# A change to a kernel

A Trainium2 kernel in raw Bass. Each change is traced through the code before it is run; then its result is given, and at the end why.

## The inputs

From the reference program:

~~~python
kernel_name = 'mk_flamingo_gated_d2_seqx_r8_c5c51d'
~~~

The reference program's inputs, by name, type and shape:

~~~text
x: float32 [128, 64, 128]
ctx_1024: float32 [128, 64, 128]
mask_1x1xSxS2_ik0: int32 [1, 1, 64, 64]
g_xattn: float32 [2]
g_ffn: float32 [2]
L0_xattn_Wq: float32 [128, 128]
L0_xattn_bq: float32 [128]
L0_xattn_Wk: float32 [128, 128]
L0_xattn_bk: float32 [128]
L0_xattn_Wv: float32 [128, 128]
L0_xattn_bv: float32 [128]
L0_xattn_Wo: float32 [128, 128]
L0_xattn_bo: float32 [128]
L0_ffn_gate_w: float32 [128, 4]
L0_ffn_gate_b: float32 [4]
L0_ffn_dp_w1: float32 [128, 64]
L0_ffn_dp_b1: float32 [64]
L0_ffn_dp_w2: float32 [64, 1]
L0_ffn_dp_b2: float32 [1]
L0_ffn_ew1: float32 [4, 128, 256]
L0_ffn_eb1: float32 [4, 256]
L0_ffn_ew2: float32 [4, 256, 128]
L0_ffn_eb2: float32 [4, 128]
L1_xattn_Wq: float32 [128, 128]
L1_xattn_bq: float32 [128]
L1_xattn_Wk: float32 [128, 128]
L1_xattn_bk: float32 [128]
L1_xattn_Wv: float32 [128, 128]
L1_xattn_bv: float32 [128]
L1_xattn_Wo: float32 [128, 128]
L1_xattn_bo: float32 [128]
L1_ffn_w1: float32 [512, 128]
L1_ffn_conv_w: float32 [512, 1, 3]
L1_ffn_conv_b: float32 [512]
L1_ffn_w2: float32 [128, 512]
~~~

## The kernel

This version passes the check below. Parts that the changes do not touch are left out, as marked.

~~~python
import math
import concourse.bass as bass
from concourse import mybir
from contextlib import ExitStack
F32 = mybir.dt.float32
BF16 = mybir.dt.bfloat16
F32R = mybir.dt.float32r
I32 = mybir.dt.int32
ALU = mybir.AluOpType
ACT = mybir.ActivationFunctionType
AX = mybir.AxisListType
P = 128
B, S, D = 128, 64, 128
H, HD = 16, 8
BT = P // S
T = B // BT
NPAIR = H // 2
JH, RH = 4, 4
SW = JH * S
PT, FRONT, OV, PT2 = 4, 5, 6, 7
E, HE = 4, 256
EC = E * HE // P
DPH = 64
G = 4
NG = T // G
GW = E + DPH
F = 512
FC = F // P
TAPS = 3
VW = HD + 1
LN_EPS = 1e-5
Q_EPS = 1e-5
SCALE = 1.0 / math.sqrt(HD)
NEG = 1e30
ROUND = 1.5 * 2.0 ** 23
C_ID, C_ONE, C_J, C_H, C_TIE, C_THR, C_POW, C_RND, C_EPS, C_NEG, C_ID2, C_NRND = \
    0, 128, 256, 264, 266, 282, 285, 286, 287, 288, 289, 417
C_ALL = 418
def build(nc, a, out):
    with ExitStack() as ctx:
        def sb(name, shape, dt=F32):
            return ctx.enter_context(nc.sbuf_tensor(name, shape, dt))
        def sem(name):
            return ctx.enter_context(nc.semaphore(name))
# ... lines 45 to 51 stand in the diff
        ones = const[:, C_ONE:C_ONE + P]
        ident16 = sb("ident16", [P, P], BF16)
        x_all = sb("x_all", [P, T * D])
        tg = sb("tg", [P, 4])
        graw = sb("graw", [P, 4])
        w_t = sb("w_t", [P, 2, 4, P])
        b_col = sb("b_col", [P, 2, 3])
        bo_row = sb("bo_row", [P, 2, P])
        w_v = w_t[:, :, 2, :].rearrange("p l (h w) -> p l h w", h=2)
        neg_mask = sb("neg_mask", [P, S], BF16)
        m_int = sb("m_int", [P, S], I32)
        m_keep = sb("m_keep", [P, S])
        gate_w = sb("gate_w", [P, GW])
        gate_b = sb("gate_b", [P, GW])
        dp_w2 = sb("dp_w2", [P, DPH])
        dp_b2 = sb("dp_b2", [P, 1])
        thr = sb("thr", [P, E - 1])
        ew1 = sb("ew1", [P, E, HE])
        eb1 = sb("eb1", [P, EC])
        ew2 = sb("ew2", [P, EC, P])
        eb2 = sb("eb2", [P, E * P])
        f_w1 = sb("f_w1", [P, F])
        f_w2 = sb("f_w2", [P, FC, D])
        f_cw = sb("f_cw", [P, TAPS, F])
        f_cb = sb("f_cb", [P, F])
        f_wk_hi = sb("f_wk_hi", [P, TAPS, F], F32R)
        f_wk_lo = sb("f_wk_lo", [P, TAPS, F], F32R)
        f_w2t = sb("f_w2t", [P, FC, D], BF16)
        f_s = sb("f_s", [P, 8])
        ln_st = sb("ln_st", [P, 2, 6])
        ln_mv = sb("ln_mv", [P, 4, G, 2])
        ln_ve = sb("ln_ve", [P, G])
        ln_nm = sb("ln_nm", [P, G])
        ln_rs = sb("ln_rs", [P, T])
        ln_nr = sb("ln_nr", [P, T])
        xn = sb("xn", [P, 2, D])
        a_st = sb("a_st", [P, 2, 6])
        a_mv = sb("a_mv", [P, 2, G, 2])
        a_ve = sb("a_ve", [P, G])
        a_nm = sb("a_nm", [P, G])
        a_rs = sb("a_rs", [P, G])
        a_nr = sb("a_nr", [P, G])
        a_xn = sb("a_xn", [P, G, D])
        ctx_t = sb("ctx_t", [P, 2, G * P])
        xn_t = sb("xn_t", [P, G * P])
        k_sb = sb("k_sb", [P, G * P])
        q_sb = sb("q_sb", [P, 2, G * P])
        kj = sb("kj", [P, 2, JH, G * P])
        vb = sb("vb", [P, 2, G * BT * NPAIR, 2, VW])
        smax = sb("smax", [P, H])
# ... lines 102 to 109 stand in the diff
        m_nm = sb("m_nm", [P, 2, G])
        m_rs = sb("m_rs", [P, 2, G])
        m_nr = sb("m_nr", [P, 2, G])
        m_xn = sb("m_xn", [P, G, D])
        mxt = sb("mxt", [P, G * P])
        mx_hi = sb("mx_hi", [P, 2, G * P], F32R)
        mx_lo = sb("mx_lo", [P, 2, G * P], F32R)
        ew1_hi = sb("ew1_hi", [P, EC, P], F32R)
        ew1_lo = sb("ew1_lo", [P, EC, P], F32R)
        hid_b = sb("hid_b", [P, EC, G * P])
        hid = [sb("hid_a", [P, EC, G * P]), hid_b]
        gl = sb("gl", [P, G, GW])
        gj = sb("gj", [P, G, DPH])
        gz = sb("gz", [P, G])
        gk = sb("gk", [P, G])
        gs3 = sb("gs3", [P, G, E - 1])
        gm = sb("gm", [P, G])
        gls = sb("gls", [P, G, E])
        ge = sb("ge", [P, G, E])
        g_gt = sb("g_gt", [P, G, E, E])
        g_eq = sb("g_eq", [P, G, E, E])
        g_rank = sb("g_rank", [P, G, E])
        g_sel = sb("g_sel", [P, G, E])
        g_ew = sb("g_ew", [P, G, E])
        g_sum = sb("g_sum", [P, G])
        g_rs = sb("g_rs", [P, G])
        gwt = sb("gwt", [P, 2, G, E])
        eb_t = sb("eb_t", [P, 2, E, P])
        eb_acc = sb("eb_acc", [P, 2, P])
        eb_sum = sb("eb_sum", [P, P])
# ... lines 140 to 148 left out
        zeros = sb("zeros", [P, 2, BT])
        tap_hi = sb("tap_hi", [P, 2, S + 2, BT], F32R)
        tap_lo = sb("tap_lo", [P, 2, S + 2, BT], F32R)
# ... lines 152 to 157 left out
        names = """const_in w0_in w1_in b_in bo_in moe_w_in ffn_w_in g_in mask_in
# ... lines 159 to 163 left out
            p_tr p_copied pv_mm rden_done o_norm o_tr o_copied wo_mm bo_added x_attn
# ... lines 165 to 176 left out
        def wait(eng, name, value):
            if isinstance(value, int) and value <= 0:
                return
            eng.wait_ge(s[name], value)
# ... lines 181 to 184 left out
        def lead_in(step, first, last, T=T, mod=2):
            for t in range(first, last + 1):
                step(t, t % mod, lambda k: 0 <= t + k < T)
        def run_tiles(eng, step, lead, lag, lo=2, T=T, first=None, before=(), mod=2):
# ... lines 189 to 194 left out
            straight(-lead if first is None else first, lo)
# ... lines 196 to 210 left out
        def ln_group(pool, g):
            def stat(out, a, b, op):
                pool.tensor_tensor(out, a, b, op).then_inc(s["ln_ready"], 1)
            def all_tiles(c):
                return const[:, c:c + 1].to_broadcast([P, G])
            tiles = slice(G * g, G * (g + 1))
# ... lines 217 to 219 left out
            stat(ln_nm[:], ln_mv[:, g % 4, :, 0], all_tiles(C_NEG), ALU.mult)
# ... lines 221 to 223 left out
            stat(ln_nr[:, tiles], ln_nm[:], ln_rs[:, tiles], ALU.mult)
# ... lines 225 to 233 left out
        def shifted(taps, par, k):
            return taps[:, par, k:k + S, :].rearrange("p s b -> p (s b)")
# ... lines 236 to 250 left out
        def _(sp):
# ... lines 252 to 268 left out
            def later_weights():
                load(w_t[:, 1, :, :], a["w_attn"][1], "w1_in")
# ... lines 271 to 287 left out
            load(w_t[:, 0, :, :], a["w_attn"][0], "w0_in")
# ... lines 289 to 313 left out
        def _(pool):
            pool.memset(zeros[:], 0.0).then_inc(s["zero_set"], 1)
            pool.wait_ge(s["const_in"], 16)
            def group_rstd(n, gp):
                def stat(out, a, b, op):
                    pool.tensor_tensor(out, a, b, op).then_inc(s["a_ready"], 1)
                def all_tiles(c):
                    return const[:, c:c + 1].to_broadcast([P, G])
                wait(pool, "a_mean", n + G)
                stat(a_ve[:], a_mv[:, gp, :, 1], all_tiles(C_EPS), ALU.add)
                stat(a_nm[:], a_mv[:, gp, :, 0], all_tiles(C_NEG), ALU.mult)
# ... lines 325 to 328 left out
                stat(a_nr[:], a_nm[:], a_rs[:], ALU.mult)
            def normalise_pair(n, t, j):
                wait(pool, "a_ready", n + 4)
                wait(pool, "xn_tr", n)
                g = slice(2 * j, 2 * j + 2)
                def per_tile(v):
                    return v[:, g].unsqueeze(2).to_broadcast([P, 2, D])
                xs = x_all[:, bass.ds((t + 2 * j) * D, 2 * D)].rearrange("p (g d) -> p g d", d=D)
                pool.tensor_tensor(a_xn[:, g, :], xs, per_tile(a_rs), ALU.mult).then_inc(s["a_scaled"], G // 2)
                wait(pool, "a_scaled", n + 2 * j + 2 - G)
                pool.tensor_tensor(a_xn[:, g, :], a_xn[:, g, :], per_tile(a_nr), ALU.add).then_inc(s["a_xn_ready"], G // 2)
            def expand_k(gp, h):
                pool.tensor_scalar(kj[:, gp, h, :], k_sb[:], const[:, C_J + h:C_J + h + 1], 0.0,
                                   ALU.mult, ALU.add).then_inc(s["kj_ready"], 1)
# ... lines 343 to 348 left out
            def split_ctx(L, n, gp):
# ... lines 350 to 353 left out
                pool.tensor_scalar(ctx_hi, ctx_t[:, gp, :], const[:, C_ONE:C_ONE + 1], 0.0, ALU.mult, ALU.add)\
# ... lines 355 to 363 left out
            def split_qk_weights(L):
                pool.wait_ge(s["w_hi_done"], L + 1)
                pool.tensor_tensor(w_lo, w_t[:, L, 0:2, :], w_hi, ALU.subtract).then_inc(s["w_lo_done"], 1)
# ... lines 367 to 394 left out
            def experts(u, par, has):
# ... lines 396 to 409 left out
                if has(3):
# ... lines 411 to 413 left out
                    def all_tiles(c):
                        return const[:, c:c + 1].to_broadcast([P, G])
# ... lines 416 to 418 left out
                    step(m_nm[:, 1 - par, :], m_mv[:, 1 - par, :, 0], all_tiles(C_NEG), ALU.mult)
# ... lines 420 to 422 left out
                    step(m_nr[:, 1 - par, :], m_nm[:, 1 - par, :], m_rs[:, 1 - par, :], ALU.mult)
# ... lines 424 to 428 left out
            def normalise_group(g, gp):
# ... lines 430 to 432 left out
                def per_tile(v):
                    return v[:, gp, :].unsqueeze(2).to_broadcast([P, G, D])
                xs = x_all[:, G * g * D:G * (g + 1) * D].rearrange("p (g d) -> p g d", d=D)
                pool.tensor_tensor(m_xn[:], xs, per_tile(m_rs), ALU.mult).then_inc(s["m_scaled"], 1)
                pool.wait_ge(s["m_scaled"], g + 1)
                pool.tensor_tensor(m_xn[:], m_xn[:], per_tile(m_nr), ALU.add).then_inc(s["m_xn_ready"], G)
            def split_weights(half):
                pool.wait_ge(s["ew1_hi_done"], half + 1)
                c = slice(half * EC // 2, (half + 1) * EC // 2)
                e = slice(half * E // 2, (half + 1) * E // 2)
# ... lines 443 to 445 left out
            def ternary(w, i):
                k = TERN_DVE + 3 * i
                pool.wait_ge(s["tern"], k)
                pool.tensor_scalar(w, w, f_s[:, 4 + i:5 + i], ROUND, ALU.mult, ALU.add).then_inc(s["tern"], 1)
# ... lines 450 to 453 left out
            def tap_scales():
                pool.wait_ge(s["tern"], 1)
                pool.tensor_scalar(f_cw[:], f_cw[:], f_s[:, 2:3], 0.0, ALU.mult, ALU.add).then_inc(s["cw_scaled"], 1)
            def tap_weights(tap):
# ... lines 458 to 460 left out
                pool.tensor_tensor(f_tap[:, tap, :], f_w1[:], f_cw[:, tap, :], ALU.mult).then_inc(s["tap_ready"], 1)
# ... lines 462 to 479 left out
            def ffn(t, par, has):
# ... lines 481 to 486 left out
                if has(-2):
# ... lines 488 to 491 left out
                    pool.tensor_scalar(q2[:, par, :], hact[:, par, :], sc_q[:, o, 1:2], ROUND, ALU.mult, ALU.add)\
                        .then_inc(s["q2_ready"], 1)
                if has(2):
                    in_registers(pool, t + 3)
                    pool.wait_ge(s["const_in"], 16)
                    wait(pool, "q1_done", t + 3)
                    pool.tensor_scalar(xdq[:, par, :], q1[:], -ROUND, sc_i[:, o, 0:1], ALU.add, ALU.mult)\
                        .then_inc(s["xq_ready"], 1)
                if t in (2, 4, 8):
                    ln_group(pool, {2: NG - 3, 4: NG - 2, 8: NG - 1}[t])
                if t >= 2 and has(4):
                    wait(pool, "ln_ready", LN_STEPS * ((t + 4) // G + 1))
                    wait(pool, "q1_done", t + 3)
                    wait(pool, "xn_ready", t + 4)
                    pool.tensor_scalar(xn[:, par, :], x_tile(t + 4), ln_rs[:, t + 4:t + 5], ln_nr[:, t + 4:t + 5],
                                       ALU.mult, ALU.add).then_inc(s["xn_ready"], 1)
            tap_lower()
            lead_in(ffn, -2, T + 1)
        @block.scalar
        def _(act):
            act.wait_ge(s["zero_set"], 1)
            act.activation(tg[:], zeros[:].rearrange("p a b -> p (a b)"), ACT.Tanh).then_inc(s["tanh_done"], 1)
            def scale_wo(L):
                act.wait_ge(s["w0_in" if L == 0 else "w1_in"], 16)
                act.activation(w_t[:, L, 3, :], w_t[:, L, 3, :], ACT.Copy, scale=tg[:, L:L + 1])\
                    .then_inc(s["wo_scaled"], 1)
            def exponentials(n, p, half):
                wait(act, "sub_done", 2 * n + half + 1)
                v = prob[:, p, half * 512:(half + 1) * 512]
                act.activation(v, v, ACT.Exp, scale=SCALE).then_inc(s["exp_done"], 1)
            def copy_p(n, half):
                wait(act, "pv_mm", n)
                wait(act, "p_tr", 2 * n + half + 1)
                act.activation(prob_t[:, 4 * half:4 * half + 4, :].rearrange("p i q -> p (i q)"),
# ... lines 526 to 533 stand in the diff
            def split_qk_weights(L):
                act.wait_ge(s["w0_in" if L == 0 else "w1_in"], 16)
                act.activation(w_hi, w_t[:, L, 0:2, :], ACT.Copy).then_inc(s["w_hi_done"], 1)
            def copy_xn(src, parts=False):
                if parts:
                    act.activation(xn_hi, src, ACT.Copy)
                act.activation(xn_t[:], src, ACT.Copy).then_inc(s["xn_copied"], G)
            def copy_k(L, src):
                act.activation(k_sb[:], src, ACT.Identity, bias=b_col[:, L, 1:2]).then_inc(s["k_ready"], G)
            def copy_q(L, gp, src):
                act.activation(q_sb[:, gp, :].rearrange("p (g b s) -> p g b s", g=G, b=BT),
                               src.rearrange("p (g s b) -> p g b s", g=G, b=BT),
                               ACT.Identity, bias=b_col[:, L, 0:1])\
                    .then_inc(s["q_ready"], G)
            def copy_v(gp, src):
                for h in range(2):
                    p = slice(h * S, (h + 1) * S)
                    act.activation(vb[p, gp, :, h, 0:HD], src[p].rearrange("p (g v) -> p g v", v=HD), ACT.Copy)\
                        .then_inc(s["v_ready"], G // 2)
            def attention(L, beside=()):
                beside = dict(beside)
                def step(t, k, has):
                    n = L * T + t
                    j, gpar, par = k % G, k // G, k % 2
                    if has(-3):
                        copy_o(L, n - 3)
                    if has(-1):
                        copy_p(n - 1, 0)
                        copy_p(n - 1, 1)
                    if has(0):
# ... lines 564 to 647 left out
            def split_weights(half):
                act.wait_ge(s["moe_w_in"], 16 * MOE_LOADS)
                c = slice(half * EC // 2, (half + 1) * EC // 2)
                e = slice(half * E // 2, (half + 1) * E // 2)
# ... lines 652 to 672 left out
            def first_groups():
# ... lines 674 to 683 left out
                copy_q(0, 0, bank[PT2])
# ... lines 685 to 691 left out
                copy_v(0, bank[OV])
# ... lines 693 to 731 left out
            def clear_edges():
                act.wait_ge(s["zero_set"], 1)
                for tap in (tap_hi, tap_lo):
                    for par in range(2):
                        act.activation(tap[:, par, 0:S + 2:S + 1, :], zeros[:], ACT.Copy).then_inc(s["edges_set"], 1)
# ... lines 737 to 764 left out
            attention1_tail()
            lead_in(ffn, 2, T + 4)
        @block.vector
        def _(dve):
            def first_stats(u):
                dve.wait_ge(x_in[u], 16)
                for j in range(G):
                    dve.bn_stats(m_st[:, u, j, :], x_tile(G * u + j)).then_inc(s["a_ln"], 1)
                dve.wait_ge(s["a_ln"], G * (u + 1))
                for j in range(G):
                    dve.bn_aggr(a_mv[:, u, j, :], m_st[:, u, j, :]).then_inc(s["a_mean"], 1)
            first_stats(0)
            dve.memset(vb[:].rearrange("p a g h v -> p (a g h v)"), 0.0).then_inc(s["vb_set"], 1)
            first_stats(1)
            dve.wait_ge(s["const_in"], 16)
            dve.tensor_copy(ident16[:], const[:, C_ID2:C_ID2 + P]).then_inc(s["ident16_done"], 1)
            dve.wait_ge(s["vb_set"], 1)
            dve.wait_ge(s["k_ready"], G)
            for h in range(JH):
                dve.tensor_scalar(kj[:, 0, h, :], k_sb[:], const[:, C_J + h:C_J + h + 1], None, ALU.mult)\
                    .then_inc(s["kj_ready"], 1)
            for par in range(2):
                dve.tensor_copy(vb[:, par, :, :, HD],
                                const[:, C_H:C_H + 2].unsqueeze(1).to_broadcast([P, G * BT * NPAIR, 2]))\
                    .then_inc(s["vb_set"], 1)
            def scale_bo(L):
                dve.tensor_scalar(bo_row[:, L, :], bo_row[:, L, :], tg[:, L:L + 1], None, ALU.mult)\
                    .then_inc(s["setup_v"], 1)
            def masks():
                dve.wait_ge(s["mask_in"], 16)
# ... lines 795 to 814 stand in the diff
                    n = L * T + t
                    j, gpar, par = k % G, k // G, k % 2
                    if has(12):
                        if L == 1:
                            wait(dve, "y_v", E * (t + 13))
                        elif j == 0:
                            dve.wait_ge(x_in[1 - gpar], group_loads(t + 12, 1 - gpar))
                        wait(dve, "a_mean", n + 12)
                        if j == 0:
                            wait(dve, "a_ready", n + 12 - G)
                        dve.bn_stats(a_st[:, par, :], x_tile(t + 12)).then_inc(s["a_ln"], 1)
                        wait(dve, "a_ln", n + 13)
                    if L == 1 and has(-5):
                        ln_stats(dve, t - 5)
                    if has(0):
                        wait(dve, "scores_mm", n + 1)
                        wait(dve, "sub_done", 2 * n)
                        dve.tensor_reduce(smax[:].rearrange("p (r h) -> p r h", r=RH), sc, AX.X, ALU.max).then_inc(s["smax_done"], 1)
                    if has(12):
                        dve.bn_aggr(a_mv[:, 1 - gpar, j, :], a_st[:, par, :]).then_inc(s["a_mean"], 1)
                    if L == 1 and has(-5):
                        ln_mean_ready(dve, t - 5)
                        ln_mean(dve, t - 5)
                    if has(0):
                        wait(dve, "smax_done", n + 1)
                        wait(dve, "p_tr", 2 * (n - 1))
                        for half in range(2):
                            g = slice(2 * half, 2 * half + 2)
                            m = smax[:, half * 8:half * 8 + 8].rearrange("p (r h) -> p r h", r=2)
                            dve.tensor_tensor(
                                prob[:, par, half * 512:(half + 1) * 512].rearrange("p (r h k) -> p r h k", r=2, k=S),
                                sc[:, g], m.unsqueeze(3).to_broadcast([P, 2, JH, S]), ALU.subtract)\
# ... lines 847 to 849 left out
                    if has(-4):
                        residual(n - 4, t - 4)
# ... lines 852 to 856 left out
            def per_tile(v, n):
                return v[:].unsqueeze(2).to_broadcast([P, G, n])
            lg = gl[:, :, 0:E]
            def gate_logits(u):
                wait(dve, "gate_mm", u + 1)
                wait(dve, "gate_done", u)
                gate(dve.tensor_tensor(gl[:], bank[FRONT][:, 0:G * GW].rearrange("p (g w) -> p g w", g=G),
                                       gate_b[:].unsqueeze(1).to_broadcast([P, G, GW]), ALU.add))
                after(u, 1)
                gate(dve.scalar_tensor_tensor(out=gj[:], in0=gl[:, :, E:GW], scalar=0.0,
                                              in1=dp_w2[:].unsqueeze(1).to_broadcast([P, G, DPH]),
                                              op0=ALU.max, op1=ALU.mult))
            def gate_compare(u):
                gate(dve.tensor_reduce(gm[:], lg, AX.X, ALU.max))
                l_row = lg.unsqueeze(2).to_broadcast([P, G, E, E])
                l_col = lg.unsqueeze(3).to_broadcast([P, G, E, E])
# ... lines 873 to 877 left out
            def gate_ties(u):
                after(u, 5)
                eq = g_eq[:].rearrange("p g e f -> p g (e f)")
                tie = const[:, C_TIE:C_TIE + E * E].unsqueeze(1).to_broadcast([P, G, E * E])
                gate(dve.tensor_tensor(eq, eq, tie, ALU.mult))
# ... lines 883 to 886 left out
                gate(dve.tensor_tensor(gs3[:], thr[:].unsqueeze(1).to_broadcast([P, G, E - 1]),
# ... lines 888 to 896 left out
            def gate_weigh(u):
                after(u, 13)
                wait(dve, "exp_gate", u + 1)
                gate(dve.tensor_tensor(g_ew[:], g_sel[:], ge[:], ALU.mult))
# ... lines 901 to 903 left out
            def gate_reciprocal(u):
                after(u, 15)
                gate(dve.reciprocal(g_rs[:], g_sum[:]))
            def gate_weights(u, par):
# ... lines 908 to 910 left out
                dve.scalar_tensor_tensor(out=gwt[:, par, :, :], in0=g_ew[:], scalar=tg[:, 2:3],
                                         in1=per_tile(g_rs, E), op0=ALU.mult, op1=ALU.mult)\
# ... lines 913 to 919 left out
            def combine(g, gp, j, e):
# ... lines 921 to 927 left out
                dve.scalar_tensor_tensor(out=dst, in0=bank[6 + j % 2][:, e * P:(e + 1) * P],
                                         scalar=gwt[:, gp, j, e:e + 1], in1=src, op0=ALU.mult, op1=ALU.add)\
# ... lines 930 to 997 left out
                dve.tensor_scalar(thr[:], const[:, C_THR:C_THR + E - 1], dp_b2[:], None, ALU.subtract)\
                    .then_inc(s["thr_done"], 1)
            def tern(ins):
                ins.then_inc(s["tern"], 1)
            def weight_sum(i, w):
                dve.wait_ge(s["ffn_w_in"], 64)
                dve.tensor_reduce(f_s[:, i:i + 1], w, AX.X, ALU.add, apply_absolute_value=True).then_inc(s["ffn_sum"], 1)
            def weight_scales():
                dve.wait_ge(s["sum_mm"], 1)
                tern(dve.tensor_scalar(f_s[:, 2:4], bank[FRONT][:, G * GW:G * GW + 2], 1.0 / (F * D), Q_EPS,
                                       ALU.mult, ALU.max))
            def means(g):
                group_means_ready(g)
                group_means(g, g % 2)
            def attention0_tail():
                n = T - 1
                relu(0, 0, 1)
                divide(n - 1, n - 1)
                residual(n - 3, n - 3)
                dve.wait_ge(s["thr_done"], 1)
                gate_ties(0)
                split_mx(1, 1)
                relu(0, 0, 3)
                divide(n, n)
                residual(n - 2, n - 2)
                gate_counts(0)
                gate_select(0)
                residual(n - 1, n - 1)
                gate_weigh(0)
                gate_sum(0)
# ... lines 1028 to 1034 stand in the diff
                dve.wait_ge(s["tern"], 1)
                tern(dve.reciprocal(f_s[:, 4:6], f_s[:, 2:4]))
                tern(dve.tensor_scalar(f_s[:, 6:7], f_s[:, 3:4], tg[:, 3:4], None, ALU.mult))
                dve.wait_ge(s["tern"], TERN_DVE)
                dve.tensor_scalar(sc_f[:], ones[:, 0:2], 1.0 / 127.0, None, ALU.mult).then_inc(s["sc_set"], 1)
                dve.tensor_scalar(sc_m[:], ones[:, 0:2], 1.0, None, ALU.mult).then_inc(s["sc_set"], 1)
            def first_bias():
                dve.wait_ge(s["bo_in"], 16)
                dve.wait_ge(s["tanh_done"], 2)
                scale_bo(0)
            attention1 = attention(1)
            run_tiles(dve, attention(0), 12, 0, first=-4, before={
                0: first_bias,
                T - 16: lambda: scale_bo(1), T - 15: masks, T - 14: thresholds,
                T - 12: lambda: group_stats(0, 0), T - 11: lambda: means(0),
                T - 10: lambda: group_stats(1, 1), T - 9: lambda: means(1),
                T - 8: lambda: weight_sum(0, f_w1[:]), T - 7: lambda: weight_sum(1, f_w2[:].rearrange("p c d -> p (c d)")),
                T - 6: lambda: group_stats(2, 0), T - 5: lambda: means(2),
                T - 3: lambda: split_mx(0, 0),
                T - 2: lambda: (gate_logits(0), weight_scales()), T - 1: lambda: gate_compare(0)}, **TILES8)
            attention0_tail()
            run_tiles(dve, experts, 3, 0, T=NG, first=1, before={
                NG - 4: lambda: (ffn_scales(), lead_in(attention1, -12, -9, mod=8)),
                NG - 3: lambda: lead_in(attention1, -8, -5, mod=8),
                NG - 1: lambda: lead_in(attention1, -4, -1, mod=8)})
            last = (NG - 1, (NG - 1) % 2)
            combine_tile(*last, 0)
            combine_tile(*last, 1)
            lead_in(attention1, 0, 0, mod=8)
            combine_tile(*last, 2)
            combine_tile(*last, 3)
            def ffn(t, par, has):
                o = 1 - par
                scales = has(3) or has(-1)
                if has(-5):
                    wait(dve, "out_mm", t - 4)
                    wait(dve, "sc_late", t - 4)
                    dve.scalar_tensor_tensor(out=x_tile(t - 5), in0=bank[6][:, 0:P], scalar=sc_l[:, o:o + 1],
                                             in1=x_tile(t - 5), op0=ALU.mult, op1=ALU.add).then_inc(s["x_out"], 1)
                if has(-3):
                    wait(dve, "x_out", t - 4)
                    dve.tensor_scalar(sc_l[:, o:o + 1], sc_i[:, par, 1:2], f_s[:, 6:7], None, ALU.mult)\
                        .then_inc(s["sc_late"], 1)
                late = T - 7 + t if 2 <= t < 7 else None
                if late is not None:
# ... lines 1080 to 1085 left out
                if late is not None:
# ... lines 1087 to 1090 left out
                        wait(dve, "sc_v", t + 3)
                    dve.tensor_reduce(sc_m[:, 1:2], hact[:, o, :], AX.X, ALU.max, apply_absolute_value=True)\
                        .then_inc(s["h_max"], 1)
                if late is not None:
                    ln_mean(dve, late)
                if has(0):
                    wait(dve, "conv_mm", t + 1)
                    wait(dve, "silu_done", t - 1)
                    dve.tensor_tensor(hpre[:, par, :], bank[par], f_cb[:], ALU.add).then_inc(s["hpre_done"], 1)
                if scales:
                    if has(-1):
                        wait(dve, "h_max", t)
                    else:
                        wait(dve, "x_max", t + 4)
                    if has(1):
                        wait(dve, "xq_ready", t + 2)
                    if has(-3):
                        wait(dve, "sc_late", t - 2)
                    dve.scalar_tensor_tensor(out=sc_i[:, par, :], in0=sc_m[:], scalar=Q_EPS, in1=sc_f[:],
                                             op0=ALU.max, op1=ALU.mult).then_inc(s["sc_v"], 1)
                    dve.wait_ge(s["sc_v"], t + 4)
                    if not has(-1) and has(1):
                        wait(dve, "q1_done", t + 2)
                    dve.reciprocal(sc_q[:, par, :], sc_i[:, par, :]).then_inc(s["sc_ready"], 1)
            def attention1_tail():
                n, t = 2 * T - 1, T - 1
                divide(n - 1, n - 1)
                residual(n - 3, t - 3)
                lead_in(ffn, 0, 0)
                divide(n, n)
# ... lines 1121 to 1127 stand in the diff
                T - 2: lambda: lead_in(ffn, -1, -1)}, **TILES8)
            attention1_tail()
            lead_in(ffn, 2, T + 4)
        @block.tensor
        def _(pe):
            def tr(dst, src):
                return pe.transpose(dst, src, ident)
            pe.wait_ge(s["const_in"], 16)
# ... lines 1136 to 1141 stand in the diff
                last.then_inc(s["p_tr"], 1)
            def values(n, k):
                v0 = k % G * BT * NPAIR
                if k % G == 0:
# ... lines 1146 to 1168 stand in the diff
            def project_q(L, dst):
                pe.matmul(dst, w_t[:, L, 0, :], xn_t[:], start=True, stop=True).then_inc(s["q_mm"], G)
            def project_parts(w, hi, lo, name):
                pe.matmul(bank[FRONT], w_hi[:, w, :], hi, start=True, stop=False)
                pe.matmul(bank[FRONT], w_hi[:, w, :], lo, start=False, stop=False)
                pe.matmul(bank[FRONT], w_lo[:, w, :], hi, start=False, stop=True).then_inc(s[name], G)
            def project_v(L, gp, dst):
                for i in range(G * BT):
                    for h in range(2):
                        last = pe.matmul(dst[h * S:(h + 1) * S, i * S:(i + 1) * S],
                                         ctx_t[:, gp, i * S:(i + 1) * S], w_v[:, L, h, :],
                                         start=True, stop=True, skip_group_check=True)
                last.then_inc(s["v_mm"], G)
            def attention(L, beside=()):
                beside = dict(beside)
                def step(t, k, has):
                    n = L * T + t
                    j, gpar, par = k % G, k // G, k % 2
                    if has(0):
                        in_registers(pe, n + G, 2 * n)
                        pe.wait_ge(s["ident16_done"], 1)
                        if j == 0:
                            wait(pe, "q_ready", n + G)
                            wait(pe, "kj_ready", n + G)
                        wait(pe, "sub_done", 2 * n)
                        if L == 1:
                            for r in range(RH):
                                c = slice(r % 2 * 64, r % 2 * 64 + 64)
                                pe.matmul(bank[r][:, 0:SW].rearrange("p (h k) -> p h k", k=S), ident16[c, :],
                                          neg_mask[c, :].unsqueeze(1).to_broadcast([64, JH, S]),
                                          start=True, stop=False, skip_group_check=True)
                        for b in range(BT):
                            q = slice(b * S, (b + 1) * S)
                            g = slice(j * P + b * S, j * P + (b + 1) * S)
                            for r in range(RH):
                                c = slice(r * 32, r * 32 + 32)
                                last = pe.matmul(bank[r][q, 0:SW], q_sb[c, gpar, g], kj[c, gpar, :, g],
                                                 start=(L == 0), stop=True, skip_group_check=True)
# ... lines 1207 to 1216 stand in the diff
                        transpose_p(n - 1, (k - 1) % 8, 0)
                        transpose_p(n - 1, (k - 1) % 8, 1)
                    if isinstance(t, int) and t in beside:
                        beside[t]()
                    if j == 0 and has(4):
                        f = n + 4
                        if whole(t, 0):
                            pe.wait_ge(ctx_ld[1 - gpar], group_loads(f, 1 - gpar))
                            wait(pe, "xn_copied", f + G)
                            project_k(L, 1 - gpar, bank[FRONT])
                        else:
                            if isinstance(t, int):
                                pe.wait_ge(s["w_lo_done"], L + 1)
                            wait(pe, "ctx_lo_done", parts_done(L, f))
                            wait(pe, "xn_copied", f + G)
                            project_parts(1, ctx_hi, ctx_lo, "k_mm")
                    if j == 1 and has(3):
                        wait(pe, "k_ready", n + 3 + G)
                        if whole(t, 1):
                            project_q(L, bank[FRONT])
                        else:
                            wait(pe, "xn_lo_done", parts_done(L, n + 3))
                            project_parts(0, xn_hi, xn_lo, "q_mm")
                    if j == 2 and has(2):
                        wait(pe, "q_ready", n + 2 + G)
                        project_v(L, 1 - gpar, bank[FRONT])
                    if j == 3 and has(5):
                        f = n + 5
                        wait(pe, "a_xn_ready", f + G)
                        wait(pe, "v_ready", f)
                        for i in range(G):
                            last = tr(bank[FRONT][:, i * P:(i + 1) * P], a_xn[:, i, :])
                        last.then_inc(s["xn_tr"], G)
                return step
            def keep_busy(n):
                for _ in range(n):
                    pe.matmul(bank[OV][:, 0:P], ident, ident, start=True, stop=True)
            def first_group_front():
# ... lines 1255 to 1258 left out
                for j in range(G):
                    pe.wait_ge(s["a_xn_ready"], j + 1)
                    last = tr(bank[PT][:, j * P:(j + 1) * P], a_xn[:, j, :])
                last.then_inc(s["xn_tr"], G)
                pe.wait_ge(s["xn_copied"], G)
                project_q(0, bank[PT2])
                project_v(0, 0, bank[OV])
            def beside_first_scores():
                pe.wait_ge(s["a_xn_ready"], 2 * G)
                pe.wait_ge(s["k_ready"], G)
                for j in range(G):
                    last = tr(bank[FRONT][:, j * P:(j + 1) * P], a_xn[:, j, :])
# ... lines 1271 to 1299 left out
            def transpose_mx(g):
                wait(pe, "m_xn_ready", G * (g + 1))
                wait(pe, "gate_v", GATE_STEPS * (g - 1) + 1)
                for j in range(G):
                    last = tr(bank[FRONT][:, j * P:(j + 1) * P], m_xn[:, j, :])
# ... lines 1305 to 1332 left out
                if not has(1):
                    lead_in(attention1, -4, -4, mod=8)
                if has(-1):
                    y_tile(u - 1, o, 2)
                if has(0):
                    hidden(u, par, 6, bank[2])
                    hidden(u, par, 7, bank[3])
                if not has(1):
                    lead_in(attention1, -3, -3, mod=8)
                if has(-1):
                    y_tile(u - 1, o, 3)
            def first_gate():
                mx_ready(0)
                pe.wait_ge(s["ffn_sum"], 2)
                pe.matmul(bank[FRONT][:, G * GW:G * GW + 2], ones, f_s[:, 0:2], start=True, stop=True)\
                    .then_inc(s["sum_mm"], 1)
                gate_mm(0)
            def first_group():
                pe.wait_ge(s["v_ready"], T)
                transpose_mx(0)
            def first_hidden():
                pe.wait_ge(s["gate_v"], 1)
                pe.wait_ge(s["tern"], 1)
                pe.wait_ge(s["ew1_lo_done"], 1)
                hidden(0, 0, 0, bank[FRONT])
            def second_group():
                pe.wait_ge(s["relu_a"], 1)
                transpose_mx(1)
            def attention0_tail():
                n = T - 1
# ... lines 1363 to 1370 stand in the diff
                hidden(0, 0, 3, bank[3])
                values(n, n % 8)
                project_o(0, n - 2)
                transpose_o(n - 1, n - 1)
                pe.wait_ge(s["ew1_lo_done"], 2)
                hidden(0, 0, 4, bank[0])
                hidden(0, 0, 5, bank[1])
                wait(pe, "o_norm", n + 1)
                project_o(0, n - 1)
                transpose_o(n, n)
                hidden(0, 0, 6, bank[2])
                project_o(0, n)
                hidden(0, 0, 7, bank[3])
            attention1 = attention(1, {T - 2: lambda: first_xq(), T - 1: lambda: second_xq()})
            first_group_front()
            run_tiles(pe, attention(0, {
                0: beside_first_scores,
                T - 5: first_group, T - 3: first_gate, T - 2: first_hidden, T - 1: second_group}), 5, 0, first=0, **TILES8)
            attention0_tail()
            run_tiles(pe, experts, 1, 0, T=NG, first=1)
            pe.wait_ge(s["wo_scaled"], 2)
            pe.wait_ge(s["w1_in"], 16)
            last = (NG - 1, (NG - 1) % 2)
            lead_in(attention1, -2, -2, mod=8)
            y_tile(*last, 0)
            y_tile(*last, 1)
            lead_in(attention1, -1, -1, mod=8)
            pe.wait_ge(s["mask_v"], 2)
            lead_in(attention1, 0, 0, mod=8)
            y_tile(*last, 2)
# ... lines 1401 to 1408 left out
            def transpose_xq(t, par):
                wait(pe, "xq_ready", t + 1)
                tr(bank[FRONT][:, 0:P], xdq[:, par, :]).then_inc(s["xq_tr"], 1)
            def ffn(t, par, has):
                o = 1 - par
                if has(0):
                    wait(pe, "hpre_done", t - 1)
                    wait(pe, "xlo_done", t + 1)
                    for tap in range(TAPS):
                        conv_tap(par, tap)
                if has(2):
                    transpose_xq(t + 2, par)
                if has(-4):
                    pe.wait_ge(q2t_in[par], q2t_loads(t - 4, par))
                    wait(pe, "x_out", t - 4)
                    for c in range(FC):
                        last = pe.matmul(bank[6][:, 0:P], q2t[:, par, c * P:(c + 1) * P], f_w2t[:, c, :],
                                         start=(c == 0), stop=(c == FC - 1))
                    last.then_inc(s["out_mm"], 1)
            def first_xq():
                pe.wait_ge(s["v_ready"], 2 * T)
                transpose_xq(0, 0)
            def second_xq():
                pe.wait_ge(s["xhi_copied"], 1)
                transpose_xq(1, 1)
            def attention1_tail():
                n = 2 * T - 1
                pe.wait_ge(s["sub_done"], 4 * T)
                pe.wait_ge(s["tap_copied"], TAPS)
                pe.wait_ge(s["tap_split"], TAPS)
                pe.wait_ge(s["edges_set"], 4)
# ... lines 1440 to 1447 stand in the diff
                conv_tap(0, 2)
                values(n, n % 8)
                project_o(1, n - 2)
                transpose_o(n - 1, n - 1)
                transpose_xq(2, 0)
                pe.wait_ge(s["xlo_done"], 2)
                conv_tap(1, 0)
                wait(pe, "o_norm", n + 1)
                project_o(1, n - 1)
                transpose_o(n, n)
                conv_tap(1, 1)
                conv_tap(1, 2)
                project_o(1, n)
                transpose_xq(3, 1)
            run_tiles(pe, attention1, 5, 0, first=1, **TILES8)
            attention1_tail()
            pe.wait_ge(s["w2t_copied"], 1)
            pe.wait_ge(s["ident16_done"], 1)
            lead_in(ffn, 2, T + 3)
def constants(np):
    c = np.zeros((P, C_ALL), np.float32)
    p = np.arange(P)
    c[:, C_ID:C_ID + P] = np.eye(P)
    c[:, C_ONE:C_ONE + P] = 1
    for j in range(JH):
        c[:, C_J + j] = (p // HD) % JH == j
    c[:, C_ID2:C_ID2 + P] = p[:, None] % S == p[None, :] % S
    for h in range(2):
        c[:, C_H + h] = p // S == h
    for e in range(E):
# ... lines 1478 to 1490 left out
def layouts(np, v):
    def attn_weights(L):
        w = [v[f"L{L}_xattn_W{n}"].T for n in "qkvo"]
        w[2] = w[2].reshape(D, NPAIR, 2, HD).transpose(0, 2, 1, 3).reshape(D, P)
        return np.stack(w, 1)
    return {
        "x": v["x"].reshape(NG, G, BT, S, D).transpose(0, 3, 2, 1, 4).reshape(NG, P, G * D),
        "ctx": v["ctx_1024"].reshape(NG, G * P, D).transpose(0, 2, 1),
        "mask": np.concatenate([v["mask_1x1xSxS2_ik0"][0, 0]] * BT, 0),
# ... lines 1500 to 1509 left out
def kernel(**inputs):
# ... lines 1511 to 1527 left out
    return np.ascontiguousarray(y.reshape(T, S, BT, D).transpose(0, 2, 1, 3).reshape(B, S, D))
~~~

## The check

Each version is built for the chip and then run in the instruction-level simulator with its race detector on. The run must end, and the outputs must be finite and agree with the reference within bounds. A version can fail by a data race, a semaphore race, a deadlock, NaN or inf, wrong values, a read of memory that it has not written, or a refusal by the build. The simulator fills memory that was never written with NaN and refuses most reads of bytes that still belong to an earlier tile.

## Change 1, to the kernel above

~~~diff
--- before.py
+++ after.py
@@ -45,7 +45,8 @@
         score = ctx.enter_context(nc.psum_tensor("score", [P, RH * 512], F32))
         bank = [score[:, i * 512:(i + 1) * 512] for i in range(RH)] + \
             [ctx.enter_context(nc.psum_tensor(f"bank{i}", [P, 512], F32))[:] for i in range(RH, 8)]
-        o_tr_ps, wo_ps = bank[OV][:, 2 * P:3 * P], bank[OV][:, 3 * P:4 * P]
+        o_tr_ps, wo_ps = bank[PT2][:, 0:P], bank[OV][:, 3 * P:4 * P]
+        ov_ps = bank[OV][:, 0:BT * H * VW].rearrange("p (b c) -> p b c", b=BT)
         sc = score[:].rearrange("p (r w) -> p r w", r=RH)[:, :, 0:SW].rearrange("p r (h k) -> p r h k", k=S)
         const = sb("const", [P, C_ALL])
         ident = const[:, C_ID:C_ID + P]
@@ -102,8 +103,8 @@
         prob = sb("prob", [P, 2, H * S])
         prob_t = sb("prob_t", [P, NPAIR, P])
         rden = sb("rden", [P, H])
-        o_n = sb("o_n", [P, 2, P])
-        o_t = sb("o_t", [P, P])
+        o_n = sb("o_n", [P, 2, BT, P])
+        o_t = sb("o_t", [P, 2, P])
         m_st = sb("m_st", [P, 2, G, 6])
         m_mv = sb("m_mv", [P, 2, G, 2])
         m_ve = sb("m_ve", [P, 2, G])
@@ -526,8 +527,8 @@
                                bank[(PT, PT2)[half]], ACT.Copy).then_inc(s["p_copied"], 1)
             def copy_o(L, n):
                 wait(act, "o_tr", n + 1)
-                wait(act, "wo_mm", n)
-                act.activation(o_t[:].rearrange("p (s b) -> p b s", b=BT),
+                wait(act, "wo_mm", n - 1)
+                act.activation(o_t[:, n % 2, :].rearrange("p (s b) -> p b s", b=BT),
                                o_tr_ps.rearrange("p (b s) -> p b s", b=BT),
                                ACT.Identity, bias=b_col[:, L, 2:3])\
                     .then_inc(s["o_copied"], 1)
@@ -795,20 +796,19 @@
                 dve.tensor_scalar(m_keep[:], m_int[:], 0.0, None, ALU.not_equal).then_inc(s["mask_v"], 1)
                 dve.wait_ge(s["mask_v"], 1)
                 dve.tensor_scalar(neg_mask[:], m_keep[:], 1.0, NEG, ALU.subtract, ALU.mult).then_inc(s["mask_v"], 1)
-            def residual(n, t, read=None):
+            def residual(n, t):
                 wait(dve, "wo_mm", n + 1)
-                wait(dve, "o_copied", n + 2 if read is None else read)
                 wait(dve, "bo_added", n + 1)
                 dve.tensor_tensor(x_tile(t), wo_ps, x_tile(t), ALU.add).then_inc(s["x_attn"], 1)
             def divide(n, k):
-                ov = bank[OV][:, 0:H * VW].rearrange("p (h v) -> p h v", h=H)
+                ov = ov_ps.rearrange("p b (h v) -> p b h v", v=VW)
                 wait(dve, "pv_mm", n + 1)
-                wait(dve, "o_copied", n)
+                wait(dve, "wo_mm", n - 1)
                 wait(dve, "o_norm", n)
-                dve.reciprocal(rden[:], ov[:, :, HD]).then_inc(s["rden_done"], 1)
+                dve.reciprocal(rden[:], ov[:, 0, :, HD]).then_inc(s["rden_done"], 1)
                 wait(dve, "rden_done", n + 1)
-                dve.tensor_tensor(o_n[:, k % 2, :].rearrange("p (h v) -> p h v", h=H), ov[:, :, 0:HD],
-                                  rden[:].unsqueeze(2).to_broadcast([P, H, HD]), ALU.mult)\
+                dve.tensor_tensor(o_n[:, k % 2].rearrange("p b (h v) -> p b h v", v=HD), ov[:, :, :, 0:HD],
+                                  rden[:].unsqueeze(1).unsqueeze(3).to_broadcast([P, BT, H, HD]), ALU.mult)\
                     .then_inc(s["o_norm"], 1)
             def attention(L):
                 def step(t, k, has):
@@ -1028,7 +1028,7 @@
                 gate_reciprocal(0)
                 gate_weights(0, 0)
                 group_stats(3, 1)
-                residual(n, n, n + 1)
+                residual(n, n)
                 relu(0, 0, 7)
                 means(3)
             def ffn_scales():
@@ -1121,7 +1121,7 @@
                 residual(n - 2, t - 2)
                 residual(n - 1, t - 1)
                 lead_in(ffn, 1, 1)
-                residual(n, t, n + 1)
+                residual(n, t)
             dve.wait_ge(s["sc_set"], 2)
             run_tiles(dve, attention1, 12, 0, first=1, before={
                 T - 4: lambda: lead_in(ffn, -3, -3), T - 3: lambda: lead_in(ffn, -2, -2),
@@ -1136,6 +1136,8 @@
             def transpose_p(n, k, half):
                 wait(pe, "exp_done", 2 * n + half + 1)
                 wait(pe, "p_copied", 2 * n + half - 1)
+                if half:
+                    wait(pe, "o_copied", n - 1)
                 for i in range(4):
                     c = (half * 4 + i) * P
                     last = tr(bank[(PT, PT2)[half]][:, i * P:(i + 1) * P], prob[:, k % 2, c:c + P])
@@ -1146,23 +1148,25 @@
                     wait(pe, "v_ready", n + G)
                 wait(pe, "o_norm", n)
                 wait(pe, "x_attn", n - 2)
-                wait(pe, "o_copied", n - 1)
                 for i in range(NPAIR):
                     if i % 4 == 0:
                         wait(pe, "p_copied", 2 * n + i // 4 + 1)
-                    for b in range(BT):
-                        q = slice(b * S, (b + 1) * S)
-                        last = pe.matmul(bank[OV][q, i * 2 * VW:(i + 1) * 2 * VW], prob_t[:, i, q],
-                                         vb[:, k // G, v0 + b * NPAIR + i, :, :].rearrange("p h v -> p (h v)"),
-                                         start=True, stop=True, skip_group_check=True)
+                    last = pe.matmul(ov_ps[:, :, i * 2 * VW:(i + 1) * 2 * VW], prob_t[:, i, :],
+                                     vb[:, k // G, v0 + i:v0 + BT * NPAIR:NPAIR, :, :].rearrange("p b h v -> p b (h v)"),
+                                     start=True, stop=True, skip_group_check=True)
                 last.then_inc(s["pv_mm"], 1)
             def transpose_o(n, k):
                 wait(pe, "o_norm", n + 1)
-                tr(o_tr_ps, o_n[:, k % 2, :]).then_inc(s["o_tr"], 1)
+                wait(pe, "o_copied", n)
+                wait(pe, "p_copied", min(2 * n + 4, 2 * T * (n // T + 1)))
+                for b in range(BT):
+                    q = slice(b * S, (b + 1) * S)
+                    last = pe.matmul(o_tr_ps[:, q], o_n[:, k % 2, b, :], ident[:, q], start=True, stop=True)
+                last.then_inc(s["o_tr"], 1)
             def project_o(L, n):
                 wait(pe, "o_copied", n + 1)
                 wait(pe, "x_attn", n)
-                pe.matmul(wo_ps, o_t[:], w_t[:, L, 3, :], start=True, stop=True)\
+                pe.matmul(wo_ps, o_t[:, n % 2, :], w_t[:, L, 3, :], start=True, stop=True)\
                     .then_inc(s["wo_mm"], 1)
             def project_k(L, gp, dst):
                 pe.matmul(dst, w_t[:, L, 1, :], ctx_t[:, gp, :], start=True, stop=True).then_inc(s["k_mm"], G)
@@ -1207,10 +1211,10 @@
                         last.then_inc(s["scores_mm"], 1)
                     if has(-2):
                         values(n - 2, (k - 2) % 8)
+                    if has(-3):
+                        transpose_o(n - 3, (k - 3) % 8)
                     if has(-4):
                         project_o(L, n - 4)
-                    if has(-3):
-                        transpose_o(n - 3, (k - 3) % 8)
                     if has(-1):
                         if L == 1 and isinstance(t, int) and t == 1:
                             pe.wait_ge(s["y_v"], E * T)
@@ -1363,8 +1367,8 @@
                 pe.wait_ge(s["sub_done"], 2 * T)
                 hidden(0, 0, 1, bank[1])
                 values(n - 1, (n - 1) % 8)
+                transpose_o(n - 2, n - 2)
                 project_o(0, n - 3)
-                transpose_o(n - 2, n - 2)
                 transpose_p(n, n % 8, 0)
                 transpose_p(n, n % 8, 1)
                 hidden(0, 0, 2, bank[2])
@@ -1440,8 +1444,8 @@
                 pe.wait_ge(s["xlo_done"], 1)
                 conv_tap(0, 0)
                 values(n - 1, (n - 1) % 8)
+                transpose_o(n - 2, n - 2)
                 project_o(1, n - 3)
-                transpose_o(n - 2, n - 2)
                 transpose_p(n, n % 8, 0)
                 transpose_p(n, n % 8, 1)
                 conv_tap(0, 1)
~~~

### Trace

1. The hunks in order.
 - Banks: `o_tr_ps` moves from OV (bank 6) to PT2 (bank 7), columns 0:128. `ov_ps` is a [P, 2, 144] view of OV columns 0:288. `wo_ps` stays at OV 384:512.
 - SBUF: `o_n` becomes [P, 2, BT, P] and `o_t` becomes [P, 2, P].
 - `copy_o`: waits `wo_mm` n-1 instead of n and writes slot `n % 2`.
 - `residual`: loses its `o_copied` wait, and two callers lose an argument.
 - `divide`: waits `wo_mm` n-1 instead of `o_copied` n, and handles two blocks.
 - `transpose_p`: the second half waits `o_copied` n-1.
 - `values`: one matmul per pair, writing both blocks, with no `o_copied` wait.
 - `transpose_o`: two matmuls against identity columns, plus waits on `o_copied` and `p_copied`.
 - `project_o`: reads slot `n % 2`.
 - Loop and both tails: `transpose_o` now precedes `project_o`.

2. Arithmetic of `values`. T=32, BT=2, NPAIR=8, VW=9. `v0 + i:v0 + BT * NPAIR:NPAIR` with v0=16, i=3 gives 19 and 27, the old indices for b=0 and b=1. For i=7, v0=48 it gives 55 and 63, the last index of the 64. The moving operand is [128, 2, 18], the output is [128, 2, 18] with block step 144, and the stationary operand is [128, 128]. The output is 36 columns inside one bank. Row q now also holds the product with the other block's V. Is that unwritten data? `dve.memset(vb...)` covers all of `vb`, and `v_ready` n+G covers the group, so it is finite.

3. Denominator. `ov[:, 0, :, HD]` serves rows of both blocks. The HD column of `vb` is written from `const[:, C_H:C_H + 2]` broadcast over every entry, so block 0 and block 1 give the same row sum. The value is right for partitions 64 to 127 as well. The multiply is [P, 2, 16, 8] on all three operands. It has three free dimensions, as the subtraction into `prob` has, and one PSUM tensor input, which VectorE accepts.

4. `transpose_o` computes `o_n[:, slot, b, :].T @ ident[:, q]`. Column j of block b takes row b*64+j of `o_n`'s block b, which is the matching pair. Wrong-block rows are multiplied by zero and are finite. The second `start=True` clears bits over the bank, but the first matmul's group is already complete. The Trainium skill's PSUM page says `first_mm` clears the bits and not the data, so columns 0:64 survive. All 128 columns are written before the increment on `last`.

5. Bank OV, middle trip N=12. PE issues `values(10)`, `transpose_o(9)`, `project_o(8)`. `values(10)` waits `o_norm` 10, so `divide(9)` has read, and `x_attn` 8, so `residual(7)` has read. The last earlier OV projection is `project_o(7)`, so every VectorE reader is finished. Can `divide(10)` then read during `project_o(8)`? It waits `wo_mm` 9, which only `project_o(8)` supplies. `residual(8)` also waits `wo_mm` 9. The next PE write, `values(11)`, waits `o_norm` 11 and `x_attn` 9. Both readers are fenced. ScalarE no longer reads OV in attention, so the dropped `o_copied` waits guard nothing there.

6. Bank PT2, same trip. `transpose_o(9)` waits `p_copied` 22, so both halves through `copy_p(10)` are read, and `o_copied` 9, so `copy_o(8)` is read. `transpose_p(11, ·, 1)` waits `o_copied` 10, so `copy_o(9)` has read. ScalarE's step runs `copy_o(L, n - 3)` before `copy_p(n - 1, ·)`, so `copy_o(9)` is not queued behind the copy needing that transpose. No cycle appears. First use: `transpose_o(0)` at step 3 waits `p_copied` 4, produced by step 2's copies.

7. SBUF slots. `copy_o(9)` overwrites `o_t` slot 1, last read by `project_o(7)`; `wo_mm` 8 covers it. `divide(10)` overwrites `o_n` slot 0, last read by `transpose_o(8)`. `wo_mm` 9 implies `project_o(8)`, which waited on `copy_o(8)`, which waited on `transpose_o(8)`. `rden` is protected by `o_norm` n.

8. Layer-0 tail, n=31. PE runs `values(30)`, `transpose_o(29)` (`p_copied` 62), `project_o(28)`, then `transpose_p(31)` with `o_copied` 30, `values(31)` and `project_o(29)`. `transpose_o(30)` waits `p_copied` 64. Then `o_norm` 32 comes before `project_o(30)`, so `divide(31)` has finished with OV. `divide(31)` waits `wo_mm` 30, given by `project_o(29)`, which is already issued. `transpose_o(31)` would ask for 66, but the cap gives 64, the layer's total, so it does not hang. `project_o(31)` waits `x_attn` 31, and `residual(n - 1, n - 1)` comes earlier on VectorE. The order of ScalarE's tail copies is left out.

9. Layer 1 and reuse. For n=32, `p_copied` 68 and `o_copied` 32 are reachable. For n=63 the cap is 128. The expert stage uses banks 6 and 7, but `project_o(31)` waits `o_copied` 32, so `copy_o(31)` has left PT2 before `y_tile` is issued. On re-entry, `y_v` E*T at t=1 precedes layer 1's use of these banks. Tail 1 runs `divide(62)`, `residual(60)`, `divide(63)`, in the order PE needs.

10. Loop indices. `isinstance(t, int)` in PE's step shows that t may be a register expression. Can `n % 2` and `min(2 * n + 4, 2 * T * (n // T + 1))` take one? A comparison of expressions inside `min` could fail to build, or select the cap (64) and stall PE mid-layer. The loop body of `run_tiles` and the expression type are left out, so neither outcome can be shown. With integer trips the value is right, as step 8 has it. This stays the main open risk.

11. Space. `o_n` grows by 1024 bytes and `o_t` by 512 bytes per partition. The total cannot be formed from the printed lines.

12. Weighing. Data, bank and slot orderings close on every printed path. The riskiest new access is `transpose_o` writing PT2 beside ScalarE's copies. It is closed by its `p_copied` wait and by `wait(pe, "o_copied", n - 1)` in the second half of `transpose_p`. The unresolved item is `min` over a possibly symbolic tile index, whose deciding lines are hidden. The forecast is a pass, with considerable doubt on that account.

Verdict before the run: it passes the check (chance of passing: 56 in 100).

### Result

The version passed the check. It also gave the right result on a Trainium2 chip.

## Why change 1 passed

A near version failed with a data race:

~~~text
PsumBankConflict: PSUM bank conflict (core 0): PE WRITE(bank7) and the earlier PE WRITE(bank7) both use PSUM bank 7, partitions 0-31, and nothing orders them: the earlier instruction is PE instruction #115 and engine PE is only synchronized with PE instructions through #82. PSUM collision: two Tensor Engine matmuls from different row tiles (stationary operands at SBUF partitions 0 and 64, tiling mode 64x128) write the same PSUM bank quadrant (partitions 0-127 and 0-127) without ordering. The PE array runs different row tiles of one tiling mode concurrently; on trn2 this is NRT error 1004 (PSUM_COLLISION) at 4 or more fp32 columns per matmul and silently wrong sums at 1-2 columns.
[cut]
~~~

From that version to this one:

~~~diff
--- before.py
+++ after.py
@@ -1162,5 +1162,5 @@
                 for b in range(BT):
                     q = slice(b * S, (b + 1) * S)
-                    last = pe.transpose(o_tr_ps[:, q], o_n[q, k % 2, b, :], ident[q, q])
+                    last = pe.matmul(o_tr_ps[:, q], o_n[:, k % 2, b, :], ident[:, q], start=True, stop=True)
                 last.then_inc(s["o_tr"], 1)
             def project_o(L, n):
~~~

The change could most easily have broken in the two writes of `transpose_o` into `o_tr_ps`, both in bank 7. The near version used `pe.transpose(o_tr_ps[:, q], o_n[q, k % 2, b, :], ident[q, q])`. For b=0 and b=1 its operands start at partitions 0 and 64 and contract over 64 rows. These are two row tiles of mode 64x128. Each writes partitions 0-127 of bank 7, in different columns, with nothing between them. The message names exactly that: bank 7, stationary operands at partitions 0 and 64, tiling mode 64x128.

The passing line reads `o_n[:, k % 2, b, :]` and `ident[:, q]`, all 128 partitions in both matmuls, so no two row tiles exist. `ident[:, q]` picks rows q of block b, and the other rows are finite and multiplied by zero. They are finite because `values` multiplies all of `prob_t[:, i, :]` by both blocks of `vb`, and `divide` writes both blocks of `o_n`.

The deciding rule is that TensorE writes from different row tiles of one tiling mode into one bank and quadrant need ordering. It comes from the message and from the Trainium skill's PSUM page. Disjoint columns do not help. The page agrees with the message on error 1004 at 4 or more columns. The near version on a chip is not run.

The trace in hindsight. The forecast was right. Step 2 is false in one number: it takes T=32, but `B, S, D = 128, 64, 128` with BT=2 gives `T = B // BT` = 64. Steps 8 and 9 carry it on: the layer-0 tail is at n=63, not 31, layer 1 starts at n=64, and its tail is at n=127. The cap that step 10 names is 128, not 64. Step 4 had the largest gap: it traced both matmuls, their columns and the second `start=True`, but never asked which row tile each uses. That was the near version's fault. Step 12 instead named PT2 beside ScalarE's copies as riskiest; steps 5 to 7 close those waits, and the count 22 recounts correctly. In steps 8 and 9 the order of the waits holds, but with T=64 the counts change: `transpose_o(61)` waits `p_copied` 126, `transpose_o(63)` would ask for 130 and is capped at 128, `transpose_o(64)` waits 132, and the cap at n=127 is 256. Step 10's doubt about `min` over a register index rested on left-out lines. The result settles it: this kernel built and ran to the end, in the simulator and on a chip. Step 11 left the space total open, and the build accepted it. Step 8 left ScalarE's tail order unseen; no deadlock arose.

To carry over. When a change adds or reshapes several TensorE matmuls or transposes that write one PSUM bank, compare the start partitions and row counts of their stationary operands. Two different row tiles of one tiling mode on the same bank and quadrant need ordering, even when their output columns are disjoint.
